# A change to a kernel

A Trainium2 kernel in raw Bass. Each change is traced through the code before it is run; then its result is given, and at the end why.

## The inputs

The reference program's inputs, by name, type and shape:

~~~text
x: float32 [2, 2048, 512]
itok_B_0_7: int32 [2]
condB_tauraws: float32 [2]
cond_256: float32 [2, 128]
condB_bn2: float32 [2]
cond_1024: float32 [2, 512]
L0_cond_weight: float32 [8, 512, 512]
L0_cond_bias: float32 [8, 512]
L1_cond_tau_ctx: float32 []
L1_cond_Wg: float32 [512, 1024]
L1_cond_bg: float32 [512]
L1_cond_Wn1: float32 [128, 512]
L1_cond_bn1: float32 [128]
L1_cond_Wsoma: float32 [512, 512]
L1_cond_bsoma: float32 [512]
L1_cond_Wtemp: float32 [512, 512]
L1_cond_btemp: float32 [512]
L1_cond_Wout: float32 [512, 512]
L1_cond_gamma: float32 [512]
L1_cond_beta: float32 [512]
~~~

## The kernel

This version passes the check below. Parts that the changes do not touch are left out, as marked.

~~~python
from contextlib import ExitStack
import concourse.bass as bass
from concourse import mybir
P = 128
E = 512
KT = E // P
N = 512
D = 2
BATCH = 2
SEQ = 2048
TPB = SEQ // N
TILES = BATCH * TPB
HI, LO = 0, 1
EPS = 1e-5
ALU = mybir.AluOpType
ACT = mybir.ActivationFunctionType
F32 = mybir.dt.float32
F32R = mybir.dt.float32r
# ... lines 19 to 26 stand in the diff
            return ctx.enter_context(nc.sbuf_tensor(name, shape, dt))
        def sem(name):
            return ctx.enter_context(nc.semaphore(name))
# ... lines 30 to 36 stand in the diff
        xs_sgs = sb("xs_sgs", [P, KT, 2, N], F32R)
        ys = sb("ys", [P, KT, 2, N], F32R)
        cts = sb("cts", [P, KT + 2, 2, N], F32R)
        h1s = sb("h1s", [P, 2, N], F32R)
        xraw = sb("xraw", [P, KT, N])
        y = sb("y", [P, KT, N])
        soma = sb("soma", [P, KT, N])
        res = sb("res", [P, KT, E])
        th = sb("th", [P, 2, N])
# ... lines 46 to 51 stand in the diff
        gamma_b = sb("gamma_b", [P, E])
        beta_b = sb("beta_b", [P, E])
        vec = sb("vec", [P, V_COLS])
# ... lines 55 to 71 stand in the diff
        mv = sb("mv", [P, KT, 2])
        veps = sb("veps", [P, KT])
        rstd = sb("rstd", [P, KT])
# ... lines 75 to 81 stand in the diff
        SLOTS = 8
        stage_in = [sem(f"stage_in{s}") for s in range(SLOTS)]
        ident_zero, ident_done = sem("ident_zero"), sem("ident_done")
        diag_done = sem("diag_done")
        w_hi, w_lo = sem("w_hi"), sem("w_lo")
        w1_hi, w1_lo = sem("w1_hi"), sem("w1_lo")
        n2_hi, n2_done = sem("n2_hi"), sem("n2_done")
        setup = sem("setup")
        mh_done = sem("mh_done")
        exp_ready, exp_done = sem("exp_ready"), sem("exp_done")
        xh, xl = sem("xh"), sem("xl")
        l0_mm, g_mm, t_mm, s_mm, o_mm = (sem(f"{n}_mm") for n in ("l0", "g", "t", "s", "o"))
        n1_mm, mod_mm, yT_mm = sem("n1_mm"), sem("mod_mm"), sem("yT_mm")
# ... lines 95 to 101 stand in the diff
        blended, bl_hi, bl_lo = sem("blended"), sem("bl_hi"), sem("bl_lo")
        t_th, sg_raw, sg_hi, sg_lo = sem("t_th"), sem("sg_raw"), sem("sg_hi"), sem("sg_lo")
        res_copied, res_beta = sem("res_copied"), sem("res_beta")
        ln_stats, ln_mv, ln_centred, ln_eps, ln_rstd, result = (
            sem(f"ln_{n}") for n in ("stats", "mv", "centred", "eps", "rstd", "result"))
        def need(eng, semaphore, count):
            if not (isinstance(count, int) and count <= 0):
                eng.wait_ge(semaphore, count)
        def bits(ap):
            return ap.bitcast(F32)
        slices = ([("subj", k, wl0[:, k], 1.0) for k in range(KT)]
                  + [(w_n1, 0, wn1[:, 0], 1.0)]
                  + [(w_soma, k, wsoma[:, k], 1.0) for k in range(KT)]
                  + [(w_g, k, wg[:, k], 1.0) for k in range(2 * KT)]
                  + [(w_temp, k, wtemp[:, k], 1.0) for k in range(KT)]
                  + [(w_out, k, wout[:, k], 0.5) for k in range(KT)])
        AT_L0, AT_N1, AT_SOMA, AT_G, AT_TEMP, AT_OUT = 0, 4, 5, 9, 17, 21
        END = len(slices)
        stage = [res[:, 0], res[:, 1], res[:, 2], res[:, 3], th[:, 0], th[:, 1], normed[:, 0], normed[:, 1]]
        block = ctx.enter_context(nc.Block())
        def tr_slot(c):
            return KT + c if c < 2 else c - 2
# ... lines 124 to 142 stand in the diff
            def store(n):
# ... lines 144 to 164 stand in the diff
        def _(pe):
            def split_mm(dst, w, a, start, stop):
                pe.matmul(dst, w[HI], a[HI], start=start, stop=False)
                pe.matmul(dst, w[HI], a[LO], start=False, stop=False)
                return pe.matmul(dst, w[LO], a[HI], start=False, stop=stop)
            def cols(w, k, o):
                return [w[:, k, h, o * P:(o + 1) * P] for h in (HI, LO)]
            def pair(a, k):
                return [a[:, k, h] for h in (HI, LO)]
            def weights(count):
                pe.wait_ge(w_lo, count)
# ... lines 176 to 187 stand in the diff
            def hidden(n):
                for k in range(KT):
                    need(pe, y_lo, n * KT + k + 1)
                    m = split_mm(psB[:, 0], [wn1[:, 0, h, k * P:(k + 1) * P] for h in (HI, LO)], pair(ys, k),
                                 k == 0, k == KT - 1)
# ... lines 193 to 211 stand in the diff
                    for k in range(KT):
                        if first and o == 0:
                            weights(AT_G + k + 1)
                        split_mm(psA[:, o], cols(wg, k, o), pair(ys, k), k == 0, False)
                    for i, k in enumerate(CTX_ORDER):
                        if o == 0:
                            need(pe, ctx_lo, n * KT + i + 1)
                            if first:
# ... lines 220 to 232 stand in the diff
                        weights(AT_TEMP + k + 1)
                    need(pe, bl_lo, n * KT + k + 1)
                    for o in range(KT):
                        if k == 0:
                            need(pe, g_th, n * KT + o + 1)
                        m = split_mm(psA[:, o], cols(wtemp, k, o), pair(cts, tr_slot(k)), k == 0, k == KT - 1)
# ... lines 239 to 257 stand in the diff
                    subject_layer(n + 1)
# ... lines 259 to 275 stand in the diff
            step(3, boundary=True)
            with pe.Fori(4, TILES - 1) as n:
                step(n)
            step(TILES - 1, last=True)
        @block.scalar
        def _(act):
# ... lines 282 to 292 stand in the diff
                else:
# ... lines 294 to 303 stand in the diff
                need(act, gated, n * KT)
                need(act, yT_mm, n * KT)
                for o in range(KT):
                    need(act, l0_mm, n * KT + o + 1)
                    act.activation(y[:, o], psB[:, o], ACT.Identity, bias=bsubj[:, b, o:o + 1])
                    act.activation(ys[:, o, HI], psB[:, o], ACT.Identity, bias=bsubj[:, b, o:o + 1]).then_inc(y_hi, 1)
            def split_ctx(n, some):
                for i in some:
                    need(act, ctx_raw, n * KT + i + 1)
                    if i == 0:
                        need(act, g_mm, n * KT)
                    if i == 2:
                        need(act, t_mm, n * KT)
                    c = CTX_ORDER[i]
                    act.activation(cts[:, c, HI], tr0[:, c % 2], ACT.Copy).then_inc(ctx_hi, 1)
# ... lines 319 to 338 stand in the diff
                if c == 0:
                    need(act, t_mm, n * KT)
# ... lines 341 to 347 stand in the diff
                    need(act, g_mm, n * KT + o + 1)
                    if o >= 2:
# ... lines 350 to 357 stand in the diff
                        split_x(late_x)
                split_blend(n, KT - 1)
            def temporal_gates(n, last=False):
                for i in range(KT + 1):
                    if i < KT:
                        need(act, t_mm, n * KT + i + 1)
                        if i < 2:
                            need(act, blended, n * KT + i + 3)
                        else:
                            need(act, sg_lo, n * KT + i - 1)
                        act.activation(th[:, i % 2], psA[:, i], ACT.Tanh,
                                       bias=half_b[:, V_BTEMP + i:V_BTEMP + i + 1], scale=0.5).then_inc(t_th, 1)
                    if i >= 1:
                        need(act, sg_raw, n * KT + i)
                        act.activation(xs_sgs[:, i - 1, HI], th[:, (i - 1) % 2], ACT.Copy).then_inc(sg_hi, 1)
            def step(n, b_next, last=False, boundary=False):
                if boundary:
                    for k in range(KT):
                        act.wait_ge(diag_done, KT + k + 1)
                        if k == 0:
                            need(act, l0_mm, n * KT + KT)
                        act.activation(wl0[:, k, HI], xraw[:, k], ACT.Copy).then_inc(w1_hi, 1)
                    gates(n, late_x=n + 1)
# ... lines 381 to 411 stand in the diff
            step(0, 0)
            with act.Fori(1, 3) as n:
                step(n, 0)
            step(3, 1, boundary=True)
            with act.Fori(4, TILES - 1) as n:
                step(n, 1)
            step(TILES - 1, 1, last=True)
        @block.gpsimd
        def _(pool):
            def split_x(n):
# ... lines 422 to 463 stand in the diff
        @block.vector
        def _(dve):
            def stt(dst, a, s, b, op0, op1):
                return dve.scalar_tensor_tensor(out=dst, in0=a, scalar=s, in1=b, op0=op0, op1=op1)
            def minus(dst, a, hi):
                return dve.tensor_tensor(dst, a, bits(hi), ALU.subtract)
            links = [0]
            const = sem("const")
            def link(ins):
# ... lines 473 to 508 stand in the diff
                else:
                    stt(dst[:, LO], stage[i % SLOTS], scale, bits(dst[:, HI]), ALU.mult, ALU.subtract).then_inc(w_lo, 1)
            def y_low(n):
                for o in range(KT):
                    need(dve, y_hi, n * KT + o + 1)
                    minus(ys[:, o, LO], y[:, o], ys[:, o, HI]).then_inc(y_lo, 1)
            def context(n, some):
                if 0 in some:
# ... lines 517 to 520 left out
                for i in some:
                    c = CTX_ORDER[i]
                    dve.tensor_tensor_scan(tr0[:, c % 2], decay[:, 0:1].to_broadcast([P, N]), y[:, c],
                                           ctx_last[:, c:c + 1], ALU.mult, ALU.add).then_inc(ctx_raw, 1)
                for i in some:
                    c = CTX_ORDER[i]
                    need(dve, ctx_raw, n * KT + i + 1)
                    dve.tensor_copy(ctx_last[:, c:c + 1], tr0[:, c % 2, N - 1:N]).then_inc(ctx_kept, 1)
                    need(dve, ctx_hi, n * KT + i + 1)
                    minus(cts[:, c, LO], tr0[:, c % 2], cts[:, c, HI]).then_inc(ctx_lo, 1)
            def hidden(n):
# ... lines 532 to 546 stand in the diff
                for c in range(KT):
                    s = c % 2
                    base = n * KT * STEPS + c * STEPS
                    need(dve, g_th, n * KT + c + 1)
                    if c >= 1:
                        need(dve, blended, n * KT + c)
                    stt(th[:, s], th[:, s], 1.0, y[:, c], ALU.add, ALU.mult).then_inc(gated, 1)
# ... lines 554 to 556 left out
                    stt(tr0[:, s], th[:, s], blend[:, 0, c:c + 1], mod[:, 0], ALU.mult, ALU.mult).then_inc(trace, 1)
                    stt(tr1[:], th[:, s], blend[:, 1, c:c + 1], mod[:, 1], ALU.mult, ALU.mult).then_inc(trace, 1)
                    if c >= 1:
                        blend_low(n, c - 1)
                    for d, buf in enumerate((tr0[:, s], tr1[:])):
                        dve.wait_ge(trace, base + d + 1)
                        dve.tensor_tensor_scan(buf, decay[:, 1 + d:2 + d].to_broadcast([P, N]), buf,
                                               tr_last[:, d, c:c + 1], ALU.mult, ALU.add).then_inc(trace, 1)
                    for d, buf in enumerate((tr0[:, s], tr1[:])):
                        dve.wait_ge(trace, base + D + d + 1)
                        dve.tensor_copy(tr_last[:, d, c:c + 1], buf[:, N - 1:N]).then_inc(trace, 1)
                    dve.wait_ge(trace, base + D + D + 1)
                    dve.tensor_tensor(tr0[:, s], tr0[:, s], tr1[:], ALU.add).then_inc(blended, 1)
# ... lines 570 to 572 left out
            def soma_gate(n):
                need(dve, soma_done, n * KT + KT)
                for c in range(KT + 1):
                    if c < KT:
                        need(dve, t_th, n * KT + c + 1)
                        stt(th[:, c % 2], th[:, c % 2], 1.0, soma[:, c], ALU.add, ALU.mult).then_inc(sg_raw, 1)
                    if c >= 1:
                        need(dve, sg_hi, n * KT + c)
                        minus(xs_sgs[:, c - 1, LO], th[:, (c - 1) % 2], xs_sgs[:, c - 1, HI]).then_inc(sg_lo, 1)
            def norm(n):
                def stats_of(j):
                    need(dve, o_mm, n * KT + j + 1)
                    dve.bn_stats(stats[:, j], psA[:, j]).then_inc(ln_stats, 1)
                def aggregate(j):
                    dve.bn_aggr(mv[:, j], stats[:, j]).then_inc(ln_mv, 1)
                def centre(j):
                    need(dve, ln_mv, n * KT + j + 1)
                    stt(normed[:, j % 2], psA[:, j], mv[:, j, 0:1], gamma_b[:], ALU.subtract, ALU.mult)\
                        .then_inc(ln_centred, 1)
# ... lines 592 to 616 stand in the diff
                if not last:
                    y_low(n + 1)
                    context(n + 1, (0, 1))
                soma_gate(n)
                if not last:
                    hidden(n + 1)
                    context(n + 1, (2, 3))
                norm(n)
# ... lines 625 to 641 stand in the diff
            step(0)
            with dve.Fori(1, 3) as n:
# ... lines 644 to 650 stand in the diff
                    minus(wl0[:, k, LO], xraw[:, k], wl0[:, k, HI]).then_inc(w1_lo, 1)
                dve.wait_ge(ctx_kept, TPB * KT)
                link(dve.memset(ctx_last[:], 0.0))
            hooks.append(second_weights_low)
            step(3)
            dve.wait_ge(trace, TPB * KT * 6)
            link(dve.memset(tr_last[:], 0.0))
            with dve.Fori(4, TILES - 1) as n:
                step(n)
            step(TILES - 1, last=True)
def kernel(x, itok_B_0_7, condB_tauraws, cond_256, condB_bn2, cond_1024, L0_cond_weight, L0_cond_bias,
           L1_cond_tau_ctx, L1_cond_Wg, L1_cond_bg, L1_cond_Wn1, L1_cond_bn1, L1_cond_Wsoma, L1_cond_bsoma,
           L1_cond_Wtemp, L1_cond_btemp, L1_cond_Wout, L1_cond_gamma, L1_cond_beta):
    import numpy as np
    import concourse.bacc as bacc
    from concourse.bass_utils import run_bass_kernel_spmd
    def rows(w):
        w = np.asarray(w)
        return np.ascontiguousarray(w.T.reshape(-1, P, w.shape[0]))
    def chan(v):
        return np.asarray(v).reshape(-1, P).T
    subj = np.asarray(L0_cond_weight)
    arrays = {
        "x_t": np.ascontiguousarray(np.asarray(x).reshape(TILES, N, KT, P).transpose(0, 3, 2, 1)),
        "ids": np.asarray(itok_B_0_7).reshape(1, BATCH),
        "w_subj": np.ascontiguousarray(subj.transpose(0, 2, 1).reshape(subj.shape[0], KT, P, E)),
        "b_subj": np.ascontiguousarray(np.asarray(L0_cond_bias).reshape(-1, KT, P).transpose(0, 2, 1)),
        "w_g": rows(L1_cond_Wg),
        "w_n1": np.ascontiguousarray(rows(L1_cond_Wn1).transpose(1, 0, 2).reshape(1, P, E)),
        "w_n2": np.ascontiguousarray(np.asarray(cond_256).T),
        "w_soma": rows(L1_cond_Wsoma),
        "w_temp": rows(L1_cond_Wtemp),
        "w_out": rows(L1_cond_Wout),
# ... lines 684 to 691 stand in the diff
    nc = bacc.Bacc("TRN2", target_bir_lowering=False, num_devices=1, dynamic_dma_scratch_size=1024)
    aps = {k: nc.dram_tensor(f"in_{k}", a.shape, mybir.dt.from_np(a.dtype), kind="ExternalInput").ap()
           for k, a in arrays.items()}
    out = nc.dram_tensor("out_0", (BATCH, SEQ, E), F32, kind="ExternalOutput").ap()
    build(nc, **aps, out=out)
    r = run_bass_kernel_spmd(nc, [{f"in_{k}": a for k, a in arrays.items()}], core_ids=[0])
    return r.results[0]["out_0"]
~~~

## The check

Each version is built for the chip and then run in the instruction-level simulator with its race detector on. The run must end, and the outputs must be finite and agree with the reference within bounds. A version can fail by a data race, a semaphore race, a deadlock, NaN or inf, wrong values, a read of memory that it has not written, or a refusal by the build. The simulator fills memory that was never written with NaN and refuses most reads of bytes that still belong to an earlier tile. The race detector takes semaphore waits and drains, with what follows from them, as order. Queue order serves between TensorE's matmuls and transposes, except in the row-tile case below; on another engine it does not order a compute instruction's write after an earlier compute instruction's read, whatever the distance. It also counts as data races, when nothing orders them, two engines on one PSUM bank and 32-partition quadrant, reads included; two matmuls from different row tiles of one tiling mode into one bank and quadrant; and two Pool instructions in which different Q7 cores both read or both write the same 16 partitions, the cores being counted from each operand's start partition. A wait on an engine's compute instruction covers its earlier compute instructions. Most reads of SBUF or PSUM bytes last written under another tensor's name are refused, padding included.

## Change 1, to the kernel above

~~~diff
--- before.py
+++ after.py
@@ -19,8 +19,9 @@
 CTX_ORDER = (2, 3, 0, 1)
 V_BG, V_BSOMA, V_BTEMP, V_BN1, V_BLEND = 0, 4, 8, 12, 13
 V_COLS = 21
-S_TAU_CTX, S_TAU, S_BN2, S_COLS = 0, 1, 3, 5
-def build(nc, x_t, ids, w_subj, b_subj, w_g, w_n1, w_n2, w_soma, w_temp, w_out, vecs, scal, gamma, beta, out):
+S_COLS = 1 + D
+def build(nc, x_t, ids, w_subj, b_subj, w_g, w_n1, w_n2, w_soma, w_temp, w_out, vecs, scal, bn_2, gamma, beta, out):
+    mod_dram = nc.dram_tensor("mod_rows", (D * N,), F32).ap()
     out_v = out.rearrange("b (t j p) e -> (b t) j p e", p=P, j=KT)
     with ExitStack() as ctx:
         def sb(name, shape, dt=F32):
@@ -30,7 +31,7 @@
         wl0 = sb("wl0", [P, KT, 2, E], F32R)
         wg = sb("wg", [P, 2 * KT, 2, E], F32R)
         wn1 = sb("wn1", [P, 1, 2, E], F32R)
-        wn2 = sb("wn2", [P, D, 2, P], F32R)
+        wn2 = sb("wn2", [P, 2, P], F32R)
         wsoma = sb("wsoma", [P, KT, 2, E], F32R)
         wtemp = sb("wtemp", [P, KT, 2, E], F32R)
         wout = sb("wout", [P, KT, 2, E], F32R)
@@ -46,6 +47,7 @@
         tr0 = sb("tr0", [P, 2, N])
         tr1 = sb("tr1", [P, N])
         h1 = sb("h1", [P, N])
+        mod_row = sb("mod_row", [D, N])
         mod = sb("mod", [P, D, N])
         normed = sb("normed", [P, 2, E])
         ident = sb("ident", [P, P])
@@ -55,17 +57,19 @@
         half_b = sb("half_b", [P, V_BN1])
         bsubj = sb("bsubj", [P, BATCH, KT])
         w2raw = sb("w2raw", [P, D])
-        w2hi = sb("w2hi", [P, D])
+        w2wide = sb("w2wide", [P, P])
+        unused = sb("unused", [P, 1])
         sca = sb("sca", [P, S_COLS])
-        half_bn2 = sb("half_bn2", [P, D])
+        bn2 = sb("bn2", [D, 1])
+        half_bn2 = sb("half_bn2", [D, 1])
         decay = sb("decay", [P, 1 + D])
         exps = sb("exps", [P, 1 + D])
         bmax = sb("bmax", [P, KT])
         bexp = sb("bexp", [P, D, KT])
         bsum = sb("bsum", [P, KT])
         blend = sb("blend", [P, D, KT])
-        minus_half = sb("minus_half", [P, KT])
-        eps = sb("eps", [P, KT])
+        minus_half = sb("minus_half", [P, 1])
+        eps = sb("eps", [P, 1])
         ctx_last = sb("ctx_last", [P, KT])
         tr_last = sb("tr_last", [P, D, KT])
         stats = sb("stats", [P, KT, 6])
@@ -75,7 +79,8 @@
         idt = sb("idt", [1, BATCH], mybir.dt.int32)
         psA = ctx.enter_context(nc.psum_tensor("psA", [P, KT, N], F32))
         psB = ctx.enter_context(nc.psum_tensor("psB", [P, KT, N], F32))
-        ids_in, small_in = sem("ids_in"), sem("small_in")
+        ids_in, small_in, bsubj_in, affine_in = (sem(f"{n}_in") for n in ("ids", "small", "bsubj", "affine"))
+        x0_in = [sem(f"x0_in{c}") for c in range(KT)]
         x_in = sem("x_in")
         w1_in = sem("w1_in")
         stored = sem("stored")
@@ -95,7 +100,8 @@
         y_hi, y_lo = sem("y_hi"), sem("y_lo")
         ctx_raw, ctx_hi, ctx_lo, ctx_kept = (sem(f"ctx_{n}") for n in ("raw", "hi", "lo", "kept"))
         h1_hi, h1_lo = sem("h1_hi"), sem("h1_lo")
-        mod_th, mod_done = sem("mod_th"), sem("mod_done")
+        mod_th, mod_two = sem("mod_th"), sem("mod_two")
+        mod_sent, mod_done = sem("mod_sent"), sem("mod_done")
         soma_done = sem("soma_done")
         g_th, gated = sem("g_th"), sem("gated")
         trace = sem("trace")
@@ -124,19 +130,24 @@
         @block.sync
         def _(sp):
             sp.dma_start(idt[:], ids).then_inc(ids_in, 16)
-            sp.dma_start(xraw[:], x_t[0]).then_inc(x_in, 16)
+            def load_x0(c):
+                sp.dma_start(xraw[:, c], x_t[0, :, c]).then_inc(x0_in[c], 16)
+            load_x0(0)
             sp.wait_ge(ids_in, 16)
             sid = [sp.value_load(idt[0:1, b:b + 1], min_val=0, max_val=w_subj.shape[0] - 1) for b in range(BATCH)]
-            def subj(b, k):
-                return w_subj[bass.ds(sid[b], 1), k].rearrange("s p e -> p (s e)")
             for i, (src, k, _, _) in enumerate(slices):
                 if i >= SLOTS:
                     sp.wait_ge(w_lo, i - SLOTS + 1)
-                sp.dma_start(stage[i % SLOTS], subj(0, k) if src == "subj" else src[k]).then_inc(stage_in[i % SLOTS], 16)
+                rows_k = w_subj[bass.ds(sid[0], 1), k].rearrange("s p e -> p (s e)") if src == "subj" else src[k]
+                sp.dma_start(stage[i % SLOTS], rows_k).then_inc(stage_in[i % SLOTS], 16)
+                if i + 1 < KT:
+                    load_x0(i + 1)
                 if i == AT_N1:
                     for b in range(BATCH):
                         sp.dma_start(bsubj[:, b], b_subj[bass.ds(sid[b], 1)].rearrange("s p k -> p (s k)"))\
-                          .then_inc(small_in, 16)
+                          .then_inc(bsubj_in, 16)
+            sp.dma_start(gamma_b[:], gamma.partition_broadcast(P)).then_inc(affine_in, 16)
+            sp.dma_start(beta_b[:], beta.partition_broadcast(P)).then_inc(affine_in, 16)
             def load_x(n):
                 sp.wait_ge(xl, n * KT)
                 sp.dma_start(xraw[:], x_t[bass.ds(n, 1)].rearrange("a p k t -> p (a k) t")).then_inc(x_in, 16)
@@ -144,21 +155,33 @@
                 for j in range(KT):
                     sp.wait_ge(result, n * KT + j + 1)
                     sp.dma_start(out_v[bass.ds(n, 1), j].rearrange("a p e -> p (a e)"), res[:, j]).then_inc(stored, 16)
+            def spread_mod(n):
+                need(sp, mod_two, n + 1)
+                sp.dma_start(mod_dram.rearrange("(d n) -> d n", d=D), mod_row[:]).then_inc(mod_sent, 16)
+                need(sp, mod_sent, (n + 1) * 16)
+                need(sp, blended, n * KT)
+                sp.dma_start(mod[:].rearrange("p d n -> p (d n)"), mod_dram.partition_broadcast(P)).then_inc(mod_done, 16)
             load_x(1)
+            spread_mod(0)
             with sp.Fori(0, 2) as n:
                 load_x(n + 2)
                 store(n)
+                spread_mod(n + 1)
             sp.wait_ge(xl, 4 * KT)
             sp.dma_start(xraw[:], w_subj[bass.ds(sid[1], 1)].rearrange("s k p e -> p (s k) e")).then_inc(w1_in, 16)
             store(2)
+            spread_mod(3)
             sp.wait_ge(w1_lo, KT)
             load_x(4)
             load_x(5)
             store(3)
+            spread_mod(4)
             with sp.Fori(4, 6) as n:
                 load_x(n + 2)
                 store(n)
+                spread_mod(n + 1)
             store(6)
+            spread_mod(7)
             store(7)
             sp.wait_ge(stored, TILES * KT * 16)
         @block.tensor
@@ -176,12 +199,13 @@
             def subject_layer(n, first=False):
                 if not first:
                     need(pe, soma_done, n * KT)
-                    need(pe, res_copied, n * KT)
                 for k in range(KT):
                     if first:
                         weights(AT_L0 + k + 1)
                     need(pe, xl, n * KT + k + 1)
                     for o in range(KT):
+                        if k == 0 and o >= 2 and not first:
+                            need(pe, res_copied, n * KT + o - 3)
                         m = split_mm(psB[:, o], cols(wl0, k, o), pair(xs_sgs, k), k == 0, k == KT - 1)
                         if k == KT - 1:
                             m.then_inc(l0_mm, 1)
@@ -193,19 +217,28 @@
                 m.then_inc(n1_mm, 1)
             def modulation(n):
                 need(pe, h1_lo, n + 1)
-                for d in range(D):
-                    split_mm(psB[:, 2 + d], [wn2[:, d, h] for h in (HI, LO)], [h1s[:, h] for h in (HI, LO)],
-                             True, True).then_inc(mod_mm, 1)
+                split_mm(psB[:, 2], [wn2[:, h] for h in (HI, LO)], [h1s[:, h] for h in (HI, LO)],
+                         True, True).then_inc(mod_mm, 1)
             def soma_layer(n, first=False):
                 for o in range(KT):
+                    if o == 1:
+                        need(pe, h1_hi, n + 1)
                     if o >= 2:
                         need(pe, soma_done, n * KT + o - 1)
                     for k in range(KT):
                         if first and o == 0:
                             weights(AT_SOMA + k + 1)
-                        m = split_mm(psB[:, o % 2], cols(wsoma, k, o), pair(ys, k), k == 0, k == KT - 1)
+                        m = split_mm(psB[:, 1 - o % 2], cols(wsoma, k, o), pair(ys, k), k == 0, k == KT - 1)
                     m.then_inc(s_mm, 1)
-            def gate_layer(n, first=False):
+            def transpose_y(n, j):
+                if j == 0:
+                    need(pe, mod_th, n + 1)
+                if j >= 2:
+                    need(pe, res_copied, n * KT + j - 1)
+                for k in range(KT):
+                    m = pe.transpose(psB[:, 2 + j % 2, k * P:(k + 1) * P], y[:, k, j * P:(j + 1) * P], ident[:])
+                m.then_inc(yT_mm, 1)
+            def gate_layer(n, first=False, last=False):
                 for o in range(KT):
                     if o == 0:
                         need(pe, ln_centred, n * KT)
@@ -220,13 +253,8 @@
                                 weights(AT_G + 2 * KT)
                         m = split_mm(psA[:, o], cols(wg, KT + k, o), pair(cts, k), False, i == KT - 1)
                     m.then_inc(g_mm, 1)
-                    if o < 2:
-                        need(pe, mod_th, n * D + o + 1)
-                    else:
-                        need(pe, res_copied, n * KT + o - 1)
-                    for k in range(KT):
-                        m = pe.transpose(psB[:, 2 + o % 2, k * P:(k + 1) * P], y[:, k, o * P:(o + 1) * P], ident[:])
-                    m.then_inc(yT_mm, 1)
+                    if not last:
+                        transpose_y(n, o)
             def temporal_layer(n, first=False):
                 for k in range(KT):
                     if first:
@@ -239,19 +267,22 @@
                         if k == KT - 1:
                             m.then_inc(t_mm, 1)
             def output_layer(n, first=False):
-                for k in range(KT):
-                    if first:
-                        weights(AT_OUT + k + 1)
+                def product(k, j):
+                    return split_mm(psA[:, j], [xs_sgs[:, k, h, j * P:(j + 1) * P] for h in (HI, LO)],
+                                    pair(wout, k), k == 0, k == KT - 1)
+                for k in range(KT // 2):
                     need(pe, sg_lo, n * KT + k + 1)
                     for j in range(KT):
                         if k == 0:
                             need(pe, t_th, n * KT + j + 1)
-                        m = split_mm(psA[:, j], [xs_sgs[:, k, h, j * P:(j + 1) * P] for h in (HI, LO)],
-                                     pair(wout, k), k == 0, k == KT - 1)
-                        if k == KT - 1:
-                            m.then_inc(o_mm, 1)
+                        product(k, j)
+                need(pe, sg_lo, n * KT + KT)
+                for j in range(KT):
+                    for k in range(KT // 2, KT):
+                        m = product(k, j)
+                    m.then_inc(o_mm, 1)
             def step(n, first=False, last=False, boundary=False):
-                gate_layer(n, first)
+                gate_layer(n, first, last)
                 if boundary:
                     pe.wait_ge(w1_lo, KT)
                 if not last:
@@ -259,17 +290,22 @@
                 temporal_layer(n, first)
                 if not last:
                     hidden(n + 1)
-                output_layer(n, first)
+                else:
+                    for j in range(KT):
+                        transpose_y(n, j)
+                if first:
+                    weights(END)
+                output_layer(n)
                 if not last:
                     modulation(n + 1)
                     soma_layer(n + 1)
             subject_layer(0, first=True)
             weights(AT_N1 + 1)
             hidden(0)
-            pe.wait_ge(n2_done, D)
+            soma_layer(0, first=True)
+            pe.wait_ge(n2_done, 1)
             pe.wait_ge(ident_done, 1)
             modulation(0)
-            soma_layer(0, first=True)
             step(0, first=True)
             with pe.Fori(1, 3) as n:
                 step(n)
@@ -282,11 +318,7 @@
             act.dma_start(vec[:], vecs).then_inc(small_in, 16)
             act.dma_start(sca[:], scal.partition_broadcast(P)).then_inc(small_in, 16)
             act.dma_start(w2raw[:], w_n2).then_inc(small_in, 16)
-            act.dma_start(gamma_b[:], gamma.partition_broadcast(P)).then_inc(small_in, 16)
-            act.dma_start(beta_b[:], beta.partition_broadcast(P)).then_inc(small_in, 16)
-            act.wait_ge(exp_ready, 1)
-            act.activation(exps[:], sca[:, 0:1 + D], ACT.Exp).then_inc(exp_done, 1)
-            act.activation(bexp[:], bexp[:], ACT.Exp).then_inc(exp_done, 1)
+            act.dma_start(bn2[:], bn_2).then_inc(small_in, 16)
             def split_weight(i):
                 if i < KT:
                     act.wait_ge(diag_done, i + 1)
@@ -294,10 +326,9 @@
                     act.wait_ge(stage_in[i % SLOTS], 16 * (i // SLOTS + 1))
                 _, _, dst, scale = slices[i]
                 act.activation(dst[:, HI], stage[i % SLOTS], ACT.Copy, scale=scale).then_inc(w_hi, 1)
-            def split_x(n, first=False):
-                need(act, x_in, (n + 1) * 16)
-                if not first:
-                    need(act, o_mm, (n - 1) * KT)
+            def split_x(n):
+                need(act, x_in, n * 16)
+                need(act, o_mm, (n - 1) * KT)
                 for c in range(KT):
                     act.activation(xs_sgs[:, c, HI], xraw[:, c], ACT.Copy).then_inc(xh, 1)
             def make_y(n, b):
@@ -319,20 +350,18 @@
             def hidden(n):
                 need(act, n1_mm, n + 1)
                 need(act, h1_lo, n)
-                need(act, mod_mm, n * D)
+                need(act, mod_mm, n)
                 act.activation(h1[:], psB[:, 0], ACT.Gelu, bias=vec[:, V_BN1:V_BN1 + 1])
                 act.activation(h1s[:, HI], psB[:, 0], ACT.Gelu, bias=vec[:, V_BN1:V_BN1 + 1]).then_inc(h1_hi, 1)
             def modulation(n):
-                need(act, blended, n * KT)
-                for d in range(D):
-                    need(act, mod_mm, n * D + d + 1)
-                    act.activation(mod[:, d], psB[:, 2 + d], ACT.Tanh, bias=half_bn2[:, d:d + 1], scale=0.5)\
-                       .then_inc(mod_th, 1)
-            def soma_act(n):
+                need(act, mod_done, n * 16)
+                need(act, mod_mm, n + 1)
+                act.activation(mod_row[:], psB[0:D, 2], ACT.Tanh, bias=half_bn2[:], scale=0.5).then_inc(mod_th, 1)
+            def soma_act(n, some=range(KT)):
                 need(act, sg_raw, n * KT)
-                for o in range(KT):
+                for o in some:
                     need(act, s_mm, n * KT + o + 1)
-                    act.activation(soma[:, o], psB[:, o % 2], ACT.Gelu, bias=vec[:, V_BSOMA + o:V_BSOMA + o + 1])\
+                    act.activation(soma[:, o], psB[:, 1 - o % 2], ACT.Gelu, bias=vec[:, V_BSOMA + o:V_BSOMA + o + 1])\
                        .then_inc(soma_done, 1)
             def split_blend(n, c):
                 need(act, blended, n * KT + c + 1)
@@ -341,7 +370,10 @@
                 if c == 2:
                     need(act, g_mm, n * KT + KT)
                 act.activation(cts[:, tr_slot(c), HI], tr0[:, c % 2], ACT.Copy).then_inc(bl_hi, 1)
-            def gates(n, late_x=None):
+            def copy_residual(n, j):
+                need(act, yT_mm, n * KT + j + 1)
+                act.activation(res[:, j], psB[:, 2 + j % 2], ACT.Copy).then_inc(res_copied, 1)
+            def gates(n, late_x=None, last=False):
                 need(act, sg_lo, n * KT)
                 need(act, stored, n * KT * 16)
                 for o in range(KT):
@@ -350,8 +382,8 @@
                         need(act, blended, n * KT + o - 1)
                     act.activation(th[:, o % 2], psA[:, o], ACT.Tanh, bias=half_b[:, V_BG + o:V_BG + o + 1], scale=0.5)\
                        .then_inc(g_th, 1)
-                    need(act, yT_mm, n * KT + o + 1)
-                    act.activation(res[:, o], psB[:, 2 + o % 2], ACT.Copy).then_inc(res_copied, 1)
+                    if not last:
+                        copy_residual(n, o)
                     if o >= 1:
                         split_blend(n, o - 1)
                     if o == 2 and late_x is not None:
@@ -381,31 +413,49 @@
                 else:
                     if not last:
                         split_x(n + 1)
-                    gates(n)
+                    gates(n, last=last)
                 if not last:
                     make_y(n + 1, b_next)
                     split_ctx(n + 1, (0, 1))
                 temporal_gates(n)
+                if last:
+                    for j in range(KT):
+                        copy_residual(n, j)
                 if not last:
                     hidden(n + 1)
                     split_ctx(n + 1, (2, 3))
                     modulation(n + 1)
                     soma_act(n + 1)
-            split_x(0, first=True)
-            for i in range(AT_G):
+            for k in range(KT):
+                act.wait_ge(x0_in[k], 16)
+                act.activation(xs_sgs[:, k, HI], xraw[:, k], ACT.Copy).then_inc(xh, 1)
+                split_weight(k)
+            act.wait_ge(exp_ready, 1)
+            act.activation(exps[:], sca[:], ACT.Exp).then_inc(exp_done, 1)
+            act.activation(bexp[:], bexp[:], ACT.Exp).then_inc(exp_done, 1)
+            act.activation(unused[:], sca[:, 0:1], ACT.Gelu)
+            for i in range(AT_N1, AT_SOMA + 3):
                 split_weight(i)
-            act.wait_ge(small_in, 16 * 7)
+            act.wait_ge(bsubj_in, 16 * BATCH)
             make_y(0, 0)
-            for i in range(AT_G, AT_G + KT):
-                split_weight(i)
+            split_weight(AT_SOMA + 3)
+            split_weight(AT_G)
             hidden(0)
+            for i in (1, 2):
+                split_weight(AT_G + i)
+            soma_act(0, (0,))
+            for i in (3, 4):
+                split_weight(AT_G + i)
+            soma_act(0, (1,))
             split_ctx(0, (0, 1))
-            for i in range(AT_G + KT, AT_TEMP):
-                split_weight(i)
-            split_ctx(0, (2, 3))
+            split_weight(AT_G + 5)
+            soma_act(0, (2,))
+            split_weight(AT_G + 6)
+            soma_act(0, (3,))
+            split_weight(AT_G + 7)
             act.wait_ge(setup, 1)
             modulation(0)
-            soma_act(0)
+            split_ctx(0, (2, 3))
             for i in range(AT_TEMP, END):
                 split_weight(i)
             act.wait_ge(w_lo, END)
@@ -422,42 +472,37 @@
                 for c in range(KT):
                     need(pool, xh, n * KT + c + 1)
                     pool.tensor_tensor(xs_sgs[:, c, LO], xraw[:, c], bits(xs_sgs[:, c, HI]), ALU.subtract).then_inc(xl, 1)
-            def add_beta(n):
-                for j in range(KT):
+            def add_beta(n, some):
+                for j in some:
                     need(pool, res_copied, n * KT + j + 1)
                     pool.tensor_tensor(res[:, j], res[:, j], beta_b[:], ALU.add).then_inc(res_beta, 1)
             def inv_std(n):
-                need(pool, ln_mv, n * KT + KT)
                 need(pool, result, n * KT)
-                pool.tensor_tensor(veps[:], mv[:, :, 1], eps[:], ALU.add).then_inc(ln_eps, 1)
-                need(pool, ln_eps, n + 1)
-                pool.tensor_tensor(rstd[:], veps[:], minus_half[:], ALU.pow).then_inc(ln_rstd, 1)
+                for j in range(KT):
+                    need(pool, ln_mv, n * KT + j + 1)
+                    pool.tensor_tensor(veps[:, j:j + 1], mv[:, j, 1:2], eps[:], ALU.add).then_inc(ln_eps, 1)
+                    need(pool, ln_eps, n * KT + j + 1)
+                    pool.tensor_tensor(rstd[:, j:j + 1], veps[:, j:j + 1], minus_half[:], ALU.pow).then_inc(ln_rstd, 1)
             pool.memset(ident[:], 0.0).then_inc(ident_zero, 1)
             pool.wait_ge(ident_zero, 1)
             pool.affine_select(out=ident[:], in_=ident[:], compare_op=ALU.not_equal, fill=1.0, base=0,
                                pattern=[[-1, P]], channel_multiplier=1).then_inc(ident_done, 1)
             pool.memset(eps[:], EPS)
             pool.memset(minus_half[:], -0.5).then_inc(mh_done, 1)
-            split_x(0)
-            pool.wait_ge(small_in, 16 * 7)
             pool.wait_ge(mh_done, 1)
-            def step(n, last=False):
-                if not last:
+            pool.wait_ge(affine_in, 32)
+            def step(n, last=False, boundary=False):
+                if not (last or boundary):
                     split_x(n + 1)
-                add_beta(n)
+                add_beta(n, range(2))
+                if boundary:
+                    split_x(n + 1)
+                add_beta(n, range(2, KT))
                 inv_std(n)
             step(0)
             with pool.Fori(1, 3) as n:
                 step(n)
-            add_two = 3 * KT
-            for j in range(2):
-                pool.wait_ge(res_copied, add_two + j + 1)
-                pool.tensor_tensor(res[:, j], res[:, j], beta_b[:], ALU.add).then_inc(res_beta, 1)
-            split_x(4)
-            for j in range(2, KT):
-                pool.wait_ge(res_copied, add_two + j + 1)
-                pool.tensor_tensor(res[:, j], res[:, j], beta_b[:], ALU.add).then_inc(res_beta, 1)
-            inv_std(3)
+            step(3, boundary=True)
             with pool.Fori(4, TILES - 1) as n:
                 step(n)
             step(TILES - 1, last=True)
@@ -473,36 +518,34 @@
                 links[0] += 1
                 ins.then_inc(const, 1)
                 dve.wait_ge(const, links[0])
-            dve.memset(ctx_last[:], 0.0)
-            link(dve.memset(tr_last[:], 0.0))
-            dve.wait_ge(small_in, 16 * 7)
-            bl = [vec[:, V_BLEND + d * KT:V_BLEND + (d + 1) * KT] for d in range(D)]
-            link(dve.tensor_tensor(bmax[:], bl[0], bl[1], ALU.max))
-            for d in range(D):
-                m = dve.tensor_tensor(bexp[:, d], bl[d], bmax[:], ALU.subtract)
-            m.then_inc(exp_ready, 1)
-            dve.tensor_scalar(half_bn2[:], sca[:, S_BN2:S_BN2 + D], 0.5, None, ALU.mult)
-            dve.tensor_scalar(half_b[:], vec[:, 0:V_BN1], 0.5, None, ALU.mult).then_inc(setup, 1)
-            for d in range(D):
-                dve.tensor_copy(wn2[:, d, HI], w2raw[:, d:d + 1].to_broadcast([P, P])).then_inc(n2_hi, 1)
-            dve.wait_ge(n2_hi, D)
-            for d in range(D):
-                minus(wn2[:, d, LO], w2raw[:, d:d + 1].to_broadcast([P, P]), wn2[:, d, HI]).then_inc(n2_done, 1)
-            dve.wait_ge(exp_done, 2)
-            link(dve.tensor_scalar(exps[:], exps[:], 1.0, None, ALU.add))
-            link(dve.reciprocal(decay[:], exps[:]))
-            link(dve.tensor_tensor(bsum[:], bexp[:, 0], bexp[:, 1], ALU.add))
-            link(dve.reciprocal(bsum[:], bsum[:]))
-            for d in range(D):
-                link(stt(blend[:, d], bexp[:, d], 0.25, bsum[:], ALU.mult, ALU.mult))
-            def add_identity(buf, k, count):
+            def small_constants():
+                dve.memset(ctx_last[:], 0.0)
+                dve.memset(w2wide[:], 0.0)
+                link(dve.memset(tr_last[:], 0.0))
+                dve.wait_ge(small_in, 16 * 4)
+                bl = [vec[:, V_BLEND + d * KT:V_BLEND + (d + 1) * KT] for d in range(D)]
+                link(dve.tensor_tensor(bmax[:], bl[0], bl[1], ALU.max))
+                for d in range(D):
+                    m = dve.tensor_tensor(bexp[:, d], bl[d], bmax[:], ALU.subtract)
+                m.then_inc(exp_ready, 1)
+                dve.tensor_scalar(half_bn2[:], bn2[:], 0.5, None, ALU.mult)
+                dve.tensor_scalar(half_b[:], vec[:, 0:V_BN1], 0.5, None, ALU.mult).then_inc(setup, 1)
+                link(dve.tensor_copy(w2wide[:, 0:D], w2raw[:]))
+                dve.tensor_copy(wn2[:, HI], w2wide[:]).then_inc(n2_hi, 1)
+                dve.wait_ge(n2_hi, 1)
+                minus(wn2[:, LO], w2wide[:], wn2[:, HI]).then_inc(n2_done, 1)
+                dve.wait_ge(exp_done, 2)
+                link(dve.tensor_scalar(exps[:], exps[:], 1.0, None, ALU.add))
+                link(dve.reciprocal(decay[:], exps[:]))
+                link(dve.tensor_tensor(bsum[:], bexp[:, 0], bexp[:, 1], ALU.add))
+                link(dve.reciprocal(bsum[:], bsum[:]))
+                for d in range(D):
+                    link(stt(blend[:, d], bexp[:, d], 0.25, bsum[:], ALU.mult, ALU.mult))
+            def add_identity(buf, k):
                 block_k = buf[:, k * P:(k + 1) * P]
                 dve.tensor_tensor(block_k, block_k, ident[:], ALU.add).then_inc(diag_done, 1)
             def split_weight(i):
                 _, _, dst, scale = slices[i]
-                if i < KT:
-                    dve.wait_ge(stage_in[i], 16)
-                    add_identity(stage[i], i, i)
                 dve.wait_ge(w_hi, i + 1)
                 if scale == 1.0:
                     minus(dst[:, LO], stage[i % SLOTS], dst[:, HI]).then_inc(w_lo, 1)
@@ -532,15 +575,14 @@
                 need(dve, h1_hi, n + 1)
                 minus(h1s[:, LO], h1[:], h1s[:, HI]).then_inc(h1_lo, 1)
             def modulation(n):
-                for d in range(D):
-                    need(dve, mod_th, n * D + d + 1)
-                    dve.tensor_scalar(mod[:, d], mod[:, d], 2.0, None, ALU.add).then_inc(mod_done, 1)
+                need(dve, mod_th, n + 1)
+                dve.tensor_scalar(mod_row[:], mod_row[:], 2.0, None, ALU.add).then_inc(mod_two, 1)
             def blend_low(n, c):
                 need(dve, bl_hi, n * KT + c + 1)
                 minus(cts[:, tr_slot(c), LO], tr0[:, c % 2], cts[:, tr_slot(c), HI]).then_inc(bl_lo, 1)
             def traces(n):
                 STEPS = 6
-                need(dve, mod_done, n * D + D)
+                need(dve, mod_done, (n + 1) * 16)
                 need(dve, trace, n * KT * STEPS)
                 need(dve, blended, n * KT)
                 need(dve, ctx_lo, n * KT + KT)
@@ -592,25 +634,28 @@
                 def finish(j):
                     need(dve, ln_centred, n * KT + j + 1)
                     need(dve, res_beta, n * KT + j + 1)
+                    need(dve, ln_rstd, n * KT + j + 1)
                     stt(res[:, j], normed[:, j % 2], rstd[:, j:j + 1], res[:, j], ALU.mult, ALU.add)\
                         .then_inc(result, 1)
-                need(dve, ln_rstd, n)
+                need(dve, ln_rstd, n * KT)
                 need(dve, result, n * KT)
                 stats_of(0)
                 for j in range(1, KT):
                     need(dve, ln_stats, n * KT + j)
                     stats_of(j)
                     aggregate(j - 1)
+                    if j >= 3:
+                        need(dve, result, n * KT + j - 2)
+                    centre(j - 1)
+                    if j == 2:
+                        finish(0)
                 need(dve, ln_stats, n * KT + KT)
-                centre(0)
+                finish(1)
                 aggregate(KT - 1)
-                centre(1)
-                need(dve, ln_rstd, n + 1)
-                for j in range(KT):
-                    finish(j)
-                    if j + 2 < KT:
-                        need(dve, result, n * KT + j + 1)
-                        centre(j + 2)
+                need(dve, result, n * KT + 2)
+                centre(KT - 1)
+                finish(2)
+                finish(3)
             hooks = []
             def step(n, last=False):
                 traces(n)
@@ -625,17 +670,26 @@
                 if not last:
                     modulation(n + 1)
             dve.wait_ge(ident_done, 1)
-            for i in range(AT_G):
+            for k in range(KT):
+                dve.wait_ge(stage_in[k], 16)
+                add_identity(stage[k], k)
+                dve.wait_ge(xh, k + 1)
+                minus(xs_sgs[:, k, LO], xraw[:, k], xs_sgs[:, k, HI]).then_inc(xl, 1)
+                split_weight(k)
+            small_constants()
+            for i in range(AT_N1, AT_SOMA + 3):
                 split_weight(i)
             y_low(0)
-            for i in range(AT_G, AT_G + KT):
-                split_weight(i)
+            split_weight(AT_SOMA + 3)
+            split_weight(AT_G)
             hidden(0)
+            for i in range(1, 5):
+                split_weight(AT_G + i)
             context(0, (0, 1))
-            for i in range(AT_G + KT, AT_TEMP):
-                split_weight(i)
+            for i in range(5, 8):
+                split_weight(AT_G + i)
+            modulation(0)
             context(0, (2, 3))
-            modulation(0)
             for i in range(AT_TEMP, END):
                 split_weight(i)
             dve.wait_ge(w_lo, END)
@@ -644,7 +698,7 @@
                 step(n)
             dve.wait_ge(w1_in, 16)
             for k in range(KT):
-                add_identity(xraw[:, k], k, KT + k)
+                add_identity(xraw[:, k], k)
             def second_weights_low():
                 for k in range(KT):
                     dve.wait_ge(w1_hi, k + 1)
@@ -684,8 +738,8 @@
         "vecs": np.ascontiguousarray(np.concatenate(
             [chan(L1_cond_bg), chan(L1_cond_bsoma), chan(L1_cond_btemp), chan(L1_cond_bn1),
              *[chan(row) for row in np.asarray(cond_1024)]], axis=1)),
-        "scal": np.concatenate([np.asarray(L1_cond_tau_ctx).reshape(1), np.asarray(condB_tauraws),
-                                np.asarray(condB_bn2)]),
+        "scal": np.concatenate([np.asarray(L1_cond_tau_ctx).reshape(1), np.asarray(condB_tauraws)]),
+        "bn_2": np.asarray(condB_bn2).reshape(D, 1),
         "gamma": np.asarray(L1_cond_gamma),
         "beta": np.asarray(L1_cond_beta),
     }
~~~

### Trace

1. Hunks in order.
   - Constants: `S_COLS` becomes 3, and a DRAM scratch `mod_rows` of 1024 floats is added.
   - SBUF: `wn2` halves; `mod_row`, `w2wide`, `unused` and `bn2` are added; `eps` and `minus_half` shrink to one column.
   - Semaphores: `bsubj_in`, `affine_in`, `x0_in[4]`, `mod_two` and `mod_sent` are added.
   - SP: x tile 0 loads in four parts, gamma and beta move to SP, and `spread_mod` is added.
   - PE: later `res_copied` wait in `subject_layer`, one modulation matmul, swapped soma banks, `transpose_y` moved in the last step, `output_layer` reordered.
   - ACT: prologue order, `modulation`, `copy_residual`.
   - Pool: per-column `inv_std`; the first split leaves Pool.
   - DVE: `small_constants`, first x low parts, `modulation`, reordered `norm`, prologue order.
   - Host: `scal` split into `scal` and `bn_2`.

2. Space. In bytes: wl0 16384, wg 32768, wn1 4096, wn2 1024, wsoma/wtemp/wout 49152, xs_sgs and ys 32768, cts 24576, h1s 4096, giving 164864. xraw/y/soma/res 32768 makes 197632; th, tr0, tr1, h1 12288 makes 209920; mod_row 2048, mod 4096, normed 4096 makes 220160; ident 512, gamma and beta 4096, w2wide 512 makes 225280. Small tensors padded to 32 bytes add about 896, giving 226176. The Trainium skill's SBUF page gives 224 KiB active, 229376, less a descriptor scratch, which this code sets to 1024: 228352. About 2.1 KB remains, so it fits unless something unseen is reserved.

3. `spread_mod(n)`. ACT writes `mod_row` from `psB[0:D, 2]`, DVE adds 2 and increments `mod_two`, SP writes DRAM, waits `mod_sent >= (n+1)*16`, then broadcasts into `mod`. The DMA page requires that completion wait between dependent DMAs, and it is there. Can `mod` be overwritten while `traces(n-1)` reads it? `need(sp, blended, n * KT)` follows the last reads. Can `mod_row` or `mod_rows` be rewritten early? ACT's `need(act, mod_done, n * 16)` requires the previous broadcast to be complete, and SP's next DRAM write follows `mod_two` from that ACT write. `traces(n)` waits `mod_done (n+1)*16`. One DMA per semaphore is in flight. All ordered.

4. Trips of SP. spread 0 precedes the loop; n=0,1 give 1,2; then 3, 4; n=4,5 give 5,6; then 7. Could `spread_mod(n+1)` after `store(n)` form a cycle? DVE runs `norm(n)` before `modulation(n+1)`, so results come first. ACT `modulation(n+1)` waits only spread n. At the boundary, `w1_lo` needs `traces(3)`, which needs spread 3, placed before that wait; `load_x(5)` needs `xl` 20 from Pool's split in step 3, independent of `store(3)`. No cycle.

5. x loads. `load_x(1)` is now the first on `x_in`, hence `need(act, x_in, n * 16)`: n=1 gives 16, n=4 gives 64 after loads 1 to 4. Tile 0 uses four separate semaphores. `xl` receives four increments from DVE and later ones from Pool: can Pool's meet an early wait? Pool needs `xh` 5, hence `load_x(1)`, which waits `xl >= 4`. Ordered. That wait also covers ACT's read of `xraw`, because DVE first waited `xh`.

6. Removed `small_in` waits. Four ACT DMAs now give 64, which DVE waits for. ACT reads `sca` and `vec` only after `exp_ready`, which follows that wait. `bsubj` has its own wait of 32; `half_b` and `half_bn2` are covered by `setup`. Pool waits `affine_in` 32 for beta. DVE has no direct wait for gamma, read by `centre` in `norm(0)`. Is it unordered? Before `norm(0)`, DVE runs `y_low(1)`, needing `y_hi` from `make_y(1)`, needing `l0_mm` of `subject_layer(1)`, needing `xl` 5 to 8 from Pool's `split_x(1)`, which comes after Pool's `affine_in` wait. The chain orders the gamma DMA before the read.

7. Prologue. DVE per k: `stage_in`, identity, `xh`, low x, `split_weight`; ACT: `x0_in`, high x, `split_weight` on `diag_done`. They match. ACT then waits `exp_ready` after slices 0 to 3, and DVE signals it before waiting `exp_done`. Slices 4 to 7, `make_y(0)`/`y_low(0)`, 8, 9 and hidden follow on both. DVE takes 10 to 13 then context (0,1); ACT does 10, 11, soma 0, 12, 13, soma 1, `split_ctx`. `s_mm` 1 needs weights 9, and `s_mm` 2 needs `h1_hi`, which ACT already issued. After slice 16 both do modulation, then context (2,3). SP's last slice 24 needs `w_lo` 17, reached before modulation, so gamma, `load_x(1)` and spread 0 follow. No deadlock.

8. `w2wide` is zeroed before a linked memset, copied into columns 0:2 with a link, then split; the matmul thus puts the two rows on partitions 0 and 1, matching `bn2` of [2,1]. All starts are at partition 0. Values equal the old broadcast weights.

9. PSUM B banks. Soma o=0 writes bank 1, whose `make_y` reader precedes the `y_lo` that hidden waits for. o=1 writes bank 0 after `h1_hi n+1`; o=2,3 wait `soma_done` 1 and 2. ACT reads `psB[:, 1 - o % 2]`, the same bank. Transpose j=0 waits `mod_th` for bank 2; j=2,3 wait copies 0 and 1. `subject_layer(n+1)` at o=2 waits `res_copied (n+1)*4-1`, three copies, covering bank 2's j=0 and 2; o=3 waits all four, covering bank 3. No conflict.

10. Last step. PE transposes after `temporal_layer`, and j=2 needs ACT's copy 0, after `temporal_gates`. Those gates depend on `t_mm` and DVE `soma_gate`, not on the output layer, so this advances. `y` is not rewritten. `copy_residual` follows the `stored` wait in `gates`.

11. `output_layer`: k=0,1 over all j, then k=2,3 per j. Each j is its own psA bank, `start` only at k=0, `stop` at k=3; the PSUM page's clearing by bank therefore hurts no other group. DVE reads bank j after `o_mm` j+1 while PE writes other banks. `gate_layer` waits all `ln_centred`.

12. `norm`. centre 0, centre 1, finish 0, then `result` 1 before centre 2 (normed 0), finish 1, `result` 2 before centre 3. Aggregate 3 follows `ln_stats` 4. Pool emits four `ln_eps` and four `ln_rstd` per tile, matched by `n*KT+j+1`. Rewriting `mv` next tile follows `ln_rstd n*KT` and `result n*KT`; `veps` and `rstd` follow `result`, whose finishes waited on `ln_rstd`. Pool finishes all `add_beta` before `inv_std`, and `res_copied` never needs `norm`, so finish 0 is not blocked forever.

13. Weighing: no fault stands. The riskiest new access is DVE's read of `gamma_b` without a direct wait, closed by `pool.wait_ge(affine_in, 32)` ahead of `split_x(1)` and the `xl` chain into `y_low(1)`. Space is the remaining small doubt. The forecast is a pass.

Verdict before the run: it passes the check (chance of passing: 85 in 100).

### Result

The version passed the check.

## Why change 1 passed

A near version failed with a data race:

~~~text
RaceCondition: Single-core race (core 0)
READ(minus_half) without proper synchronization with prior op WRITE(minus_half) which is Pool instruction #9, but this READ is only synchronized with Pool instructions through #7.
Prior Instruction I-2796 :  PL Memset out=[dt.float32@minus_half_set:[[1, 128], [1, 1]]] mode=Const constant=3204448256  update:S[mh_done]++1
Current Instruction I-2192 : ACT Activation out=[dt.float32@unused_set:[[1, 128], [1, 1]]] in=[dt.float32@minus_half_set:[[1, 128], [1, 1]], 0, 1, 0] func=ActivationFunctionType.Gelu 
~~~

From that version to this one (the hunks that bear on the fault; 14 others are left out):

~~~diff
--- before.py
+++ after.py
@@ -418,7 +432,7 @@
                 split_weight(k)
             act.wait_ge(exp_ready, 1)
-            act.activation(exps[:], sca[:, 0:1 + D], ACT.Exp).then_inc(exp_done, 1)
+            act.activation(exps[:], sca[:], ACT.Exp).then_inc(exp_done, 1)
             act.activation(bexp[:], bexp[:], ACT.Exp).then_inc(exp_done, 1)
-            act.activation(unused[:], minus_half[:, 0:1], ACT.Gelu)
+            act.activation(unused[:], sca[:, 0:1], ACT.Gelu)
             for i in range(AT_N1, AT_SOMA + 3):
                 split_weight(i)
~~~

The place that could most easily break is the added ACT operation `act.activation(unused[:], sca[:, 0:1], ACT.Gelu)`. Its result is printed nowhere as used, so it is easy to overlook, yet its input still needs an ordered writer.

Here the input is `sca`, filled by an ACT-queue DMA that increments `small_in`. DVE executes `dve.wait_ge(small_in, 16 * 4)` for the four DMAs, and only afterwards increments `exp_ready`. ACT waits `act.wait_ge(exp_ready, 1)` before the `exps` activation and the dummy Gelu. So the load is complete before the read.

In the near version the same operation read `minus_half[:, 0:1]`, written by Pool's `pool.memset(minus_half[:], -0.5).then_inc(mh_done, 1)`. The ACT waits shown before the Gelu do not include `mh_done`. ACT's order with Pool reached it through DVE: `dve.wait_ge(ident_done, 1)`, then `diag_done`. That covers the identity select, which stands before the memsets of `eps` and `minus_half`. The message says the same: the write is Pool #9 and ACT is ordered only through #7.

The deciding rule comes from the message and the check: a wait on an engine's compute instruction covers that instruction and its earlier compute instructions, never later ones. Pool itself waited `mh_done`, which orders nothing for ACT.

On a chip. No chip run of this version is shown, and a pass in the simulator leaves that open.

The trace in hindsight. The forecast was right. Step 6 decided it for the new Gelu: `sca` is read "only after `exp_ready`, which follows that wait". It did not single that operation out; step 13 ranked `gamma_b` riskier, and that chain also holds.

Step 12 is false in "`res_copied` never needs `norm`": copies of tile n follow `need(act, stored, n * KT * 16)`, hence the results of `norm(n-1)`. They need nothing from `norm(n)`, so its conclusion stands.

The space sum recounts to 226176 of about 228,200 bytes, about 2,000 left; the pass settles that doubt for this build. Step 4's "`w1_lo` needs `traces(3)`" leans on left-out lines where the hook is run.

To carry over. When an added operation discards its result, such as a dummy activation, trace its input to the writer and check that the waits already on that engine reach that exact instruction, not merely an earlier one on the writer's queue.
